# A change to a kernel

A Trainium2 kernel in raw Bass. Each change is traced through the code before it is run; then its result is given, and at the end why.

## The inputs

From the reference program:

~~~python
kernel_name = 'mk_xattn_ffn_d2_seqx_r8_7f0c51'
~~~

The reference program's inputs, by name, type and shape:

~~~text
x: float32 [32, 128, 128]
ctx_1024: float32 [32, 77, 128]
mask_1x1xSxS2_ik0: int32 [1, 1, 128, 77]
L0_xattn_wq: float32 [1024, 128]
L0_xattn_wk: float32 [256, 128]
L0_xattn_wv: float32 [256, 128]
L0_xattn_wo: float32 [128, 1024]
L0_xattn_q_norm_w: float32 [64]
L0_xattn_k_norm_w: float32 [64]
L0_ffn_wg: float32 [8, 128]
L0_ffn_w1: float32 [8, 256, 128]
L0_ffn_w3: float32 [8, 256, 128]
L0_ffn_w2: float32 [8, 128, 256]
L1_xattn_w_q: float32 [128, 128]
L1_xattn_w_k: float32 [128, 128]
L1_xattn_w_v: float32 [128, 128]
L1_xattn_w_o: float32 [128, 128]
L1_ffn_wqkv: float32 [2, 128, 1536]
L1_ffn_q_scale: float32 [2, 64]
L1_ffn_k_scale: float32 [2, 64]
L1_ffn_wo: float32 [2, 512, 128]
L1_ffn_ln_g: float32 [2, 128]
L1_ffn_ln_b: float32 [2, 128]
L1_ffn_w1: float32 [2, 128, 682]
L1_ffn_b1: float32 [2, 682]
L1_ffn_w2: float32 [2, 341, 128]
L1_ffn_b2: float32 [2, 128]
~~~

## The kernel

This version passes the check below. Parts that the changes do not touch are left out, as marked.

~~~python
from contextlib import ExitStack
import numpy as np
import concourse.bass as bass
from concourse import mybir
F32 = mybir.dt.float32
F32R = mybir.dt.float32r
BF16 = mybir.dt.bfloat16
I32 = mybir.dt.int32
U32 = mybir.dt.uint32
ALU = mybir.AluOpType
ACT = mybir.ActivationFunctionType
AX = mybir.AxisListType
NB = 32
T = 128
D = 128
SK = 77
# ... lines 17 to 20 left out
DEPTH, HL, DL = 2, 8, 64
WINDOW = 64
# ... lines 23 to 26 left out
ST = 8
# ... lines 28 to 38 left out
class It:
# ... lines 40 to 42 left out
    def b(self, lag):
        if self.static and not 0 <= self.i - lag < self.n:
            return None
        return self.i - lag
    def m(self, lag, size):
        return (self.phase - lag) % size
    def seen(self, lag):
        return not self.static or self.i >= lag
    def upto(self, lag, base=0):
        last = min(self.i - lag, self.n - 1) if self.static else self.i - lag
        return last + base + 1
# ... lines 54 to 72 left out
def past(b):
    return type(b) is not int or b >= 0
def nth(n, j, k):
    return (n - 1) * k + j
def count(b, j=1, k=1, base=0):
    return (b + base) * k + j
def program(nc, out, x_in, ctx_in, mask_in, wq0_in, wkv0_in, wo0_in, nrm0_in, wg_in, w1e_in, w3e_in, w2e_in,
            l1_in, wqkv_in, qks_in, wol_in, lng_in, w1l_in, b1l_in, w2l_in,
            ident_in, band_in, rot_in, keyi_in, head_in):
    with ExitStack() as ctx:
# ... lines 83 to 86 left out
        def at(name, shape, dt=F32):
            size = 2 if dt == BF16 else 4
            for n in shape[1:]:
                size *= n
            t = nc.alloc_sbuf_tensor_at(name, shape, dt, offset=room[0])
            room[0] += (size + 31) // 32 * 32
            assert room[0] <= nc.sbuf_usable_end, name
            return t
        R = [ctx.enter_context(nc.psum_tensor(f"slot{i}", [128, 2, 512], F32)) for i in range(4)]
        def bank(k):
            return R[k // 2][:, k % 2, :]
        X = at("X", [128, NB, D])
# ... lines 99 to 167 left out
        st = at("st", [128, ST, 6])
# ... lines 169 to 190 left out
        H2 = at("H2", [128, NB, D])
# ... lines 192 to 204 left out
        a["sqk"] = at("a_sqk", [128, 256])
        a["kr"] = at("a_kr", [128, 256])
# ... lines 207 to 210 left out
        a["rq"] = at("a_rq", [128, 2, 16])
        a["rk"] = at("a_rk", [128, 4])
        a["kn"] = at("a_kn", [128, 4, 2, 64])
        a["v"] = at("a_vt", [128, 4, 256])
        a["kb"] = at("a_kb", [128, 2, 4, 2 * SK])
# ... lines 216 to 222 stand in the diff
        a["rc"] = at("a_rc", [128, 16])
        a["pT"] = at("a_pT", [128, 16, 128])
# ... lines 225 to 284 left out
        def S(name):
            if name not in made:
                made[name] = sem(name)
            return made[name]
        def load(e):
# ... lines 290 to 295 left out
            e.dma_start(X[:, 0:NB // 2, :], x_in[:, 0:half].rearrange("p (b d) -> p b d", d=D)).then_inc(S("x0_in"), 16)
# ... lines 297 to 312 left out
        def split_act(e):
# ... lines 314 to 318 left out
            for k in range(4):
                e.activation(bandb[:, k, :], band[:], ACT.Copy).then_inc(S("high"), 1)
# ... lines 321 to 324 left out
        def split_expert_act(e, n):
            e.wait_ge(S(f"stage{n}_in"), 32)
            e.activation(half_of_experts(w13[0], n), staged_experts(n), ACT.Copy).then_inc(S("high"), 1)
# ... lines 328 to 331 left out
        def split_dve(e):
# ... lines 333 to 338 left out
            e.memset(a["kb"][:], 0.0).then_inc(S("const"), 1)
# ... lines 340 to 346 left out
            e.tensor_tensor(a["wqk"][:], nrm0[:, 0:1], nrm0[:, 1:2], ALU.mult).then_inc(S("const"), 1)
# ... lines 348 to 351 left out
        def first_stats(e, n):
            b = n * ST
            e.wait_ge(S(f"x{2 * b // NB}_in"), 16)
            for u in range(ST):
                e.bn_stats(st[:, u, :], X[:, b + u, :]).then_inc(S("stat0"), 1)
            for u in range(ST):
                e.wait_ge(S("stat0"), b + u + 1)
                e.bn_aggr(agg[:, u, :], st[:, u, :]).then_inc(S("stat"), 1)
# ... lines 360 to 376 left out
        def rows(ap, b):
            return ap[:, bass.ds(b, 1), :]
        def apart(e):
            e.sem_inc(S("apart"), 1)
# ... lines 381 to 386 left out
        def a_tensor(e):
# ... lines 388 to 390 left out
            def router(it):
                b5, b6 = it.b(5), it.b(6)
# ... lines 393 to 399 stand in the diff
                    e.wait_ge(S("r_v"), count(b6, 4, 4))
                    e.wait_ge(S("r_M"), count(b6))
                    e.wait_ge(S("r_Ms"), count(b6))
                    e.matmul(R[0][:, 0, 160:192], upper[:], r_["M"][:].rearrange("p a b -> p (a b)"), start=True, stop=False)
                    for j in range(GB):
                        for k in range(j):
                            e.matmul(R[0][:, 0, 160 + NE * j:168 + NE * j], onesb[:], r_["M"][:, k, :], start=False, stop=False)
                        mm = e.matmul(R[0][:, 0, 160 + NE * j:168 + NE * j], onesb[:], r_["Ms"][:, half_of(it, 6), :],
                                      start=False, stop=(j == GB - 1))
                    mm.then_inc(S("r_pf"), 4)
                if b5 is not None:
                    e.wait_ge(S("r_v"), count(b5, 1, 4))
                    e.transpose(R[0][:, 0, 0:128], r_["xn"][:, it.m(5, 8), :], ident[:]).then_inc(S("r_p"), 1)
            def logits(it):
                b = it.b(5)
                if b is not None:
                    e.wait_ge(S("r_v"), count(b, 2, 4))
                    e.matmul(R[0][:, 0, 128:128 + NE], r_["xT"][:], wg[:], start=True, stop=True).then_inc(S("r_p"), 1)
            def turned(it, half):
                b, slot = it.b(3), (2, 3)[half]
                if half == 0:
                    if it.seen(3):
                        e.wait_ge(S("ac_expa"), it.upto(3))
                else:
                    if it.seen(3):
                        e.wait_ge(S("ac_expb"), it.upto(3))
                e.wait_ge(S(("ac_na", "ac_nb")[half]), count(b))
                for c in range(8):
# ... lines 428 to 434 stand in the diff
                        e.wait_ge(S("ac_v"), it.upto(1))
                    if it.static:
                        if it.seen(2):
                            e.wait_ge(S("a_qTe"), it.upto(2))
                        if it.seen(4):
                            e.wait_ge(S("ac_oTe"), it.upto(4))
# ... lines 441 to 457 stand in the diff
                    if routed and it.b(5) is not None:
                        e.wait_ge(S("r_v"), count(it.b(5), 4, 4))
# ... lines 460 to 465 left out
            def body(it):
                b = it.b(2)
                if b is not None:
                    if it.seen(4):
                        e.wait_ge(S("ac_oTe"), it.upto(4))
# ... lines 471 to 477 stand in the diff
                    mm.then_inc(S("a_qT"), 1)
                b = it.b(1)
                if b is not None:
                    p = it.m(1, 2)
                    if it.seen(5):
# ... lines 483 to 513 stand in the diff
                                e.wait_ge(S("ac_pTa"), it.upto(3))
# ... lines 515 to 541 stand in the diff
                    mm.then_inc(S("a_pj"), 1)
                output(it)
# ... lines 544 to 576 left out
        def a_scalar(e):
            def body(it):
                b = it.b(2)
                if b is not None:
                    e.wait_ge(S("a_qT"), count(b))
                    e.activation(a["qT"][:].rearrange("p (a c) t -> p a (c t)", a=2), R[1][:], ACT.Copy).then_inc(S("a_qTe"), 1)
                b = it.b(1)
                if b is not None:
                    e.wait_ge(S("a_pj"), count(b, 1, 3))
# ... lines 586 to 591 stand in the diff
                    e.activation(a["pT"][0:SK, 0:8, :].rearrange("p (a c) t -> p a (c t)", a=2), R[2][0:SK, :, :], ACT.Copy)\
# ... lines 593 to 601 stand in the diff
                        e.wait_ge(S("a_qT"), count(b - 1))
                    e.activation(a["q"][:].rearrange("p (a b) -> p a b", a=2), R[0][:], ACT.Copy).then_inc(S("a_ev"), 1)
                b = it.b(2)
                if b is not None:
                    e.wait_ge(S("a_nma"), count(b))
                    exponentials(e, a, 2, 0, 4, SK, S("ac_expa"), a["rq"][:, it.m(2, 2), :])
                if it.static and it.i == NB + 2:
                    e.activation(g_["s"][:, 0, 0:2], eps[:, 0, :], ACT.Silu)
                b = it.b(3)
                if b is not None:
# ... lines 612 to 617 stand in the diff
                    exponentials(e, a, 3, 1, 4, SK, S("ac_expb"), a["rq"][:, it.m(2, 2), :])
                if it.static and 2 <= it.i <= 3:
# ... lines 620 to 630 left out
        def exponentials(e, t, slot, half, nbank, nk, done, scale=None, head=lambda h: h):
            for k in range(2 * nbank):
                h = 2 * nbank * half + k
                i = e.activation(t["p"][:, h, :], R[slot][:, k // nbank, nk * (k % nbank):nk * (k % nbank) + nk], ACT.Exp,
                                 bias=t["nm"][:, h:h + 1], scale=1.0 if scale is None else scale[:, head(h):head(h) + 1])
            i.then_inc(done, 1)
        def normalize(e, t, h, nk):
            p = t["p"][:, h, :]
            return e.tensor_tensor(p, p, t["rc"][:, h].unsqueeze(2).to_broadcast([128, h.stop - h.start, nk]), ALU.mult)
        def layernorm(e, src, dst, b, m):
            return e.tensor_scalar(dst[:, m:m + 1, :], rows(src, b), mv[:, bass.ds(b, 1), 0:1].rearrange("p a b -> p (a b)"),
                                   rs[:, bass.ds(b, 1)], ALU.subtract, ALU.mult)
        def a_vector(e):
            e.wait_ge(S("rs"), 1)
            def largest(b, it, half, slot):
# ... lines 646 to 655 stand in the diff
            def chosen(b):
                e.wait_ge(S("r_v"), count(b, 4, 4))
                e.tensor_copy(r_["id"][:, bass.ds(b - 3, GB), :], r_["ix"][:, :, 0:2]).then_inc(S("r_g"), 4)
                e.tensor_tensor(r_["dl"][:, bass.ds(b - 3, GB)], r_["mx"][:, :, 1], r_["mx"][:, :, 0], ALU.subtract)\
# ... lines 660 to 666 left out
            def places(b, h, p):
# ... lines 668 to 670 left out
                e.tensor_reduce(r_["red"][:], r_["M"][:].rearrange("p a b -> p b a"), AX.X, ALU.add).then_inc(S("r_g"), 4)
# ... lines 672 to 678 left out
                e.tensor_reduce(r_["pr"][:, bass.ds(b - 3, GB), :], r_["t"][:], AX.X, ALU.add).then_inc(S("r_g"), 16)
                e.wait_ge(S("r_g"), after_group(b, 8))
                e.tensor_copy(r_["ps"][:, p, :, :], r_["pr"][:, bass.ds(b - 3, GB), :]).then_inc(S("r_at"), 4)
            def tables(h):
# ... lines 683 to 688 left out
                e.tensor_reduce(w["nt"][:], w["gt"][:], AX.X, ALU.add).then_inc(S("h_"), 1)
                e.wait_ge(S("h_"), 9 * h + 1)
                e.tensor_tensor(w["cm"][:], order[:], w["nt"][:].unsqueeze(1).to_broadcast([128, NE, NE]), ALU.mult).then_inc(S("h_"), 1)
                e.wait_ge(S("h_"), 9 * h + 2)
                e.tensor_reduce(w["cu"][:], w["cm"][:], AX.X, ALU.add).then_inc(S("h_"), 1)
# ... lines 694 to 697 left out
                e.tensor_reduce(w["et"][:], w["ge"][:], AX.X, ALU.add).then_inc(S("h_"), 1)
            def tables_rest(h):
                w = h_
                n = slice(NT * h, NT * h + NT)
                e.tensor_tensor(w["gn"][:], w["ge"][:], w["nt"][:].unsqueeze(1).to_broadcast([128, NT, NE]), ALU.mult).then_inc(S("h_"), 1)
                e.wait_ge(S("h_"), 9 * h + 6)
                e.tensor_reduce(w["st"][:], w["gn"][:], AX.X, ALU.add).then_inc(S("h_"), 1)
                e.tensor_scalar(table["expert"][:, n], w["et"][:], float(NE - 1), None, ALU.min).then_inc(S("r_tab"), 1)
                e.wait_ge(S("h_"), 9 * h + 7)
                e.tensor_tensor(w["of"][:], tile[:], w["st"][:], ALU.subtract).then_inc(S("h_"), 1)
                e.wait_ge(S("h_"), 9 * h + 8)
                e.tensor_scalar(w["of"][:], w["of"][:], 128.0, None, ALU.mult).then_inc(S("h_"), 1)
# ... lines 710 to 718 left out
            def answers(h):
# ... lines 720 to 729 left out
                e.tensor_reduce(w["sh"][:], w["eq"][:], AX.X, ALU.add).then_inc(S("r_w"), 1)
# ... lines 731 to 733 left out
            def sums(b, half):
                h = slice(8 * half, 8 * half + 8)
                e.wait_ge(S(("ac_expa", "ac_expb")[half]), count(b))
                e.tensor_reduce(a["sum"][:, h], a["p"][:, h, :], AX.X, ALU.add).then_inc(S("a_sum"), 1)
                e.wait_ge(S("a_sum"), count(b, 1 + 2 * half, 4))
                e.reciprocal(a["rc"][:, h], a["sum"][:, h]).then_inc(S("a_sum"), 1)
            def row_normed(it):
                b5 = it.b(5)
                if b5 is not None:
                    e.wait_ge(S("ac_rs"), count(b5))
                    if past(b5 - 8):
                        e.wait_ge(S(f"r_sc{it.m(5, 8)}"), 4 * (b5 - it.m(5, 8)))
                    apart(e)
                    layernorm(e, X, r_["xn"], b5, it.m(5, 8)).then_inc(S("r_v"), 1)
            def row_turned(it):
                b5 = it.b(5)
                if b5 is not None:
                    e.wait_ge(S("r_p"), count(b5, 1, 2))
                    e.tensor_copy(r_["xT"][:], R[0][:, 0, 0:128]).then_inc(S("r_v"), 1)
            def row_chosen(it):
                b5, m = it.b(5), it.m(5, 4)
                if b5 is not None:
                    e.wait_ge(S("r_p"), count(b5, 2, 2))
                    apart(e)
                    e.max(r_["mx"][:, m, :], R[0][:, 0, 128:128 + NE]).then_inc(S("r_v"), 1)
                    e.wait_ge(S("r_v"), count(b5, 3, 4))
                    apart(e)
                    e.max_index(r_["ix"][:, m, :], r_["mx"][:, m, :], R[0][:, 0, 128:128 + NE]).then_inc(S("r_v"), 1)
# ... lines 762 to 769 left out
            def second_half(it):
                b = it.b(3)
                if b is not None:
                    e.wait_ge(S("ac_PTb"), count(b))
                    e.tensor_copy(a["pT"][0:SK, 8:16, :].rearrange("p (a c) t -> p a (c t)", a=2), R[3][0:SK, :, :])\
                        .then_inc(S("ac_pTb"), 1)
            def added(it):
                b = it.b(4)
                if b is not None:
                    e.wait_ge(S("ac_wo"), count(b))
                    e.tensor_tensor(rows(X, b), rows(X, b), R[0][:, 0:1, 0:128], ALU.add).then_inc(S("ac_add"), 1)
            def measured(it):
                b = it.b(4)
                if b is not None:
                    e.wait_ge(S("ac_add"), count(b))
                    apart(e)
                    e.bn_stats(st[:, 0, :], rows(X, b)).then_inc(S("ac_bn"), 1)
                    stats_tail(e, b, S("ac_bn"), S("ac_ag"), S("ac_ve"))
            def body(it):
# ... lines 789 to 809 stand in the diff
                group_placed(it)
                group_chosen(it)
                b = it.b(2)
                if b is not None:
                    largest(b, it, 1, 3)
                b = it.b(1)
                if b is not None:
                    e.wait_ge(S("a_var"), count(b, 3, 4))
                    if past(b - 1):
                        e.wait_ge(S("a_rq"), count(b - 1))
                    e.tensor_scalar(a["vvq"][:], a["ssq"][:], 1.0 / DH0, RMS_EPS, ALU.mult, ALU.add)\
                        .then_inc(S("a_var"), 1)
# ... lines 822 to 824 left out
                b = it.b(0)
                if b is not None:
# ... lines 827 to 832 stand in the diff
                                    a["xT"][0][:, it.m(0, 2), :].bitcast(F32), ALU.subtract).then_inc(S("ac_xl"), 1)
# ... lines 834 to 850 stand in the diff
                        split_expert_dve(e, it.i - 2)
                    if it.i < NB // ST - 1:
# ... lines 853 to 858 left out
            def shares():
# ... lines 860 to 864 left out
                e.tensor_tensor(r_["w"][:, 1, :], r_["dn"][:], r_["w"][:, 0, :], ALU.mult).then_inc(S("r_w"), 1)
# ... lines 866 to 896 left out
        def stats_tail(e, b, bn, ag, vs, k=1, j=0, base=0):
            e.wait_ge(bn, count(b, j + 1, k, base))
            apart(e)
            e.bn_aggr(agg[:, 0, :], st[:, 0, :]).then_inc(ag, 1)
            e.wait_ge(ag, count(b, j + 1, k, base))
            e.tensor_tensor(rows(mv, b), agg[:, 0:1, :], eps[:, 0:1, :], ALU.add).then_inc(vs, 1)
        def root(e, b):
            apart(e)
            return e.tensor_tensor(rs[:, bass.ds(b, 1)], mv[:, bass.ds(b, 1), 1:2].rearrange("p a b -> p (a b)"),
                                   nhalf[:, 0:1], ALU.pow)
# ... lines 907 to 910 left out
        def scatter(e, it):
            b = it.b(10)
            if b is not None:
                j = it.m(10, GB)
                e.wait_ge(S("r_at"), b + (GB - j))
                apart(e)
                for k in range(2):
                    e.indirect_dma_start(xs[half_of(it, 10)][:, :],
                                         bass.IndirectOffsetOnAxis(ap=r_["ps"][:, it.m(10, 8) // GB, j, k:k + 1], axis=0),
                                         r_["xn"][:, it.m(10, 8), :], None).then_inc(S(f"r_sc{it.m(10, 8)}"), 16)
        def a_pool(e):
            e.wait_ge(S("ctx_in"), 16)
# ... lines 923 to 962 stand in the diff
                if h == 0:
                    e.wait_ge(S("cleared1"), 16)
            pipeline(e, NB, 16, 8, body, [A_PART], cleared)
        def split_context(e, t, it, b):
            m = it.m(0, 4)
            if past(it.i - 4):
                e.wait_ge(S("a_pj"), count(it.i - 4, 2, 3))
            e.tensor_copy(t["c"][0][:, m:m + 1, :], rows(ctx_sb, b)).then_inc(S("ac_ch"), 1)
            e.wait_ge(S("ac_ch"), count(b))
            apart(e)
            e.tensor_tensor(t["c"][1][:, m:m + 1, :], rows(ctx_sb, b), t["c"][0][:, m:m + 1, :].bitcast(F32),
                            ALU.subtract).then_inc(S("ac_cl"), 1)
        LAST = SEG * NT - 1
        def first_batch(it, lag, upto=0):
            return it.static and 0 <= it.i - lag <= upto
        def tile_bank(it):
            return bank(1) if it.static else bank(it.m(0, 2))
        def b_tensor(e):
            t = g_
            expert_of = [e.alloc_register(f"expert_of{j}") for j in range(8)]
            def body(it):
                b = it.b(0)
                if b is not None:
                    m = it.m(0, 4)
# ... lines 987 to 992 stand in the diff
                    else:
                        e.wait_ge(S("b_xl"), count(b - 2))
# ... lines 995 to 997 left out
                if b is not None:
# ... lines 999 to 1002 left out
                    if past(b - 2):
# ... lines 1004 to 1034 left out
        def b_scalar(e):
            t = g_
            def body(it):
                b = it.b(0)
                if b is not None:
# ... lines 1040 to 1043 left out
                    e.activation(t["xT"][0][:, q, :], tile_bank(it)[:, 0:128], ACT.Copy).then_inc(S("b_xh"), 1)
# ... lines 1045 to 1050 left out
                if b is not None:
# ... lines 1052 to 1055 left out
                    e.activation(t["gT"][:, q, :, :].rearrange("p a b -> p (a b)"), bank(4 + q)[:, 0:256], ACT.Copy).then_inc(S("b_gT"), 1)
# ... lines 1057 to 1081 left out
        def b_sync(e):
# ... lines 1083 to 1106 left out
            def between(part):
                if part == 0:
                    routed(1)
# ... lines 1110 to 1236 left out
        def c_vector(e):
            t = c_
            e.wait_ge(S("r_w"), 11)
            def largest(b, half, slot):
                s = R[slot][:, :, 0:4 * SK].rearrange("p a (j k) -> p a j k", k=SK)
                e.wait_ge(S(("ac_Sa", "ac_Sb")[half]), count(b, base=NB))
                e.tensor_reduce(t["nm"][:, 8 * half:8 * half + 8], s, AX.X, ALU.max, negate=True)\
                    .then_inc(S(("ac_mxa", "ac_mxb")[half]), 1)
# ... lines 1245 to 1279 left out
                    e.tensor_tensor(t["kb"][0][:, it.m(3, 2), :, :], t["kh"][:].bitcast(F32).unsqueeze(1).to_broadcast([128, 4, SK]),
                                    blocks, ALU.mult)
                    e.wait_ge(S("c_sp"), count(b, 2, 3))
                    e.tensor_tensor(t["kb"][1][:, it.m(3, 2), :, :], t["kl"][:].unsqueeze(1).to_broadcast([128, 4, SK]),
                                    blocks, ALU.mult).then_inc(S("c_sp"), 1)
# ... lines 1285 to 1311 left out
        def c_pool(e):
# ... lines 1313 to 1320 left out
            def second_half(part):
                if part == 0:
                    for m in range(2):
                        e.wait_ge(S(f"b_out{m}"), 16 * SEG * NT // 4)
# ... lines 1325 to 1378 left out
        def da_tensor(e, l):
            t, B = d, NB * l
            def body(it):
# ... lines 1382 to 1385 left out
                if b is not None:
                    if it.seen(5):
                        e.wait_ge(S("d_exp"), it.upto(5, B))
# ... lines 1389 to 1394 left out
                if b is not None:
                    if it.seen(6):
                        e.wait_ge(S("d_div"), nth(it.upto(6, B), 2, 2))
# ... lines 1398 to 1402 left out
                if b is not None:
# ... lines 1404 to 1407 left out
                    if it.seen(7):
                        e.wait_ge(S("d_add"), it.upto(7, B))
# ... lines 1410 to 1412 left out
                if b is not None:
# ... lines 1414 to 1416 left out
                    for h in range(HL):
                        o = DL * (h % 2)
                        mm = e.matmul(R[2][:, h % 2, 128 * (h // 2):128 * (h // 2) + 128], t["qT"][o:o + DL, h // 2, :],
                                      t["qT"][o:o + DL, 4 + h // 2, :], start=False, stop=(h >= HL - 2))
                    mm.then_inc(S("d_S"), 1)
                b = it.b(6)
                if b is not None:
                    if it.seen(7):
                        e.wait_ge(S("d_add"), it.upto(7, B))
                    if it.seen(1):
                        e.wait_ge(S("d_hl"), it.upto(1, B))
                    e.wait_ge(S("d_div"), count(b, 2, 2, base=B))
# ... lines 1429 to 1434 stand in the diff
                    if first_batch(it, 2):
                        slot_free(e, l, 0)
                    elif past(b - 1):
# ... lines 1438 to 1444 left out
                    elif not first_batch(it, 2):
                        e.wait_ge(S("d_v"), count(b - 1, base=B))
# ... lines 1447 to 1459 stand in the diff
                    for c in range(4):
                        mm = e.matmul(R[1][:, 1, 0:128], t["oT"][:, c, :], wol[:, l, c, :], start=(c == 0), stop=(c == 3))
                    mm.then_inc(S("d_wo"), 1)
            return body
        def da_scalar(e, l):
            t, B = d, NB * l
            def body(it):
                b = it.b(4)
                if b is not None:
                    e.wait_ge(S("d_qkTp"), count(b, base=B))
                    e.activation(t["qT"][:].rearrange("p (a c) t -> p a (c t)", a=2), R[2][:], ACT.Copy).then_inc(S("d_qkT"), 1)
                b = it.b(1)
                if b is not None:
                    e.wait_ge(S("d_zT"), count(b, base=B))
                    e.activation(t["hT"][0][:, it.m(1, 2), :], z_bank(it), ACT.Copy).then_inc(S("d_hh"), 1)
                b = it.b(5)
                if b is not None:
                    e.wait_ge(S("d_PT"), count(b, base=B))
                    e.activation(t["pT"][:].rearrange("p (a c) t -> p a (c t)", a=2), R[3][:], ACT.Copy).then_inc(S("d_pT"), 1)
                b = it.b(6)
                if b is not None:
                    e.wait_ge(S("d_OT"), count(b, base=B))
                    e.activation(t["oT"][:].rearrange("p c t -> p (c t)"), R[1][:, 1, :], ACT.Copy).then_inc(S("d_oTe"), 1)
# ... lines 1483 to 1488 left out
                if b is not None:
# ... lines 1490 to 1494 left out
                    e.activation(t["sq"][:].rearrange("p (a b) -> p a b", a=2), qk_slot(it, 1)[:], ACT.Square).then_inc(S("d_sq"), 1)
                    e.wait_ge(S("d_vp"), count(b, base=B))
                    if past(b - 4):
                        e.wait_ge(S("d_PV"), count(b - 4, base=B))
# ... lines 1499 to 1501 left out
        def da_vector(e, l):
            t, B = d, NB * l
            def body(it):
# ... lines 1505 to 1520 left out
                if b is not None and l == 0:
                    if first_batch(it, 0):
                        e.wait_ge(S("ac_ch"), count(NB - 1, base=NB))
                    if it.static:
                        e.wait_ge(S("ac_rs"), count(b if b < 7 else NB - 1, base=NB))
                    e.tensor_scalar(rows(Z, b), rows(X, b), mv[:, bass.ds(b, 1), 0:1].rearrange("p a b -> p (a b)"),
                                    rs[:, bass.ds(b, 1)], ALU.subtract, ALU.mult).then_inc(S("d_zn"), 1)
# ... lines 1528 to 1536 left out
                if b is not None:
                    e.wait_ge(S("d_S"), count(b, base=B))
                    if it.seen(2):
                        e.wait_ge(S("d_v"), it.upto(2, B))
                    e.tensor_reduce(R[1][:, 0, 0:8], R[2][:].rearrange("p a (j k) -> p a j k", k=128), AX.X, ALU.max, negate=True)\
                        .then_inc(S("d_max"), 1)
                    e.wait_ge(S("d_max"), count(b, 1, 2, base=B))
                    e.tensor_tensor(t["nm"][:].rearrange("p (a j) -> p a j", a=2), R[1][:, 0, 0:8].rearrange("p (a j) -> p a j", a=2),
                                    t["r"][:, it.m(4, 4), 0:8].rearrange("p (j a) -> p a j", a=2), ALU.mult).then_inc(S("d_max"), 1)
                b = it.b(2)
                if b is not None:
                    e.tensor_reduce(t["ss"][:, p, :], t["sq"][:].rearrange("p (h d) -> p h d", d=DL), AX.X, ALU.add)\
                        .then_inc(S("d_rot"), 1)
                    e.wait_ge(S("d_rot"), count(b, 2, 3, base=B))
# ... lines 1551 to 1563 stand in the diff
                    rc = t["rc"][:].rearrange("p (a j) -> p a j", a=2)
                    e.wait_ge(S("d_PV"), count(b, base=B))
                    e.reciprocal(rc, o[:, :, :, 64]).then_inc(S("d_div"), 1)
# ... lines 1567 to 1572 stand in the diff
                    e.tensor_tensor(rows(Z, b), rows(Z, b), R[1][:, 1:2, 0:128], ALU.add).then_inc(S("d_add"), 1)
            return body
        def da_pool(e, l):
            t, B = d, NB * l
            def body(it):
                b = it.b(2)
                if b is not None:
# ... lines 1580 to 1583 left out
                    if past(b - 4):
# ... lines 1585 to 1591 left out
                if b is not None:
                    e.wait_ge(S("ac_ve"), count(b, base=B + 2 * NB))
                    root(e, b).then_inc(S("ac_rs"), 1)
            return body
        def da_sync(e, l):
# ... lines 1597 to 1599 left out
            def body(it):
# ... lines 1601 to 1603 left out
                if b is not None:
# ... lines 1605 to 1608 left out
                    if it.seen(4):
                        e.wait_ge(S("d_zT"), it.upto(4, B))
# ... lines 1611 to 1614 left out
                if b is not None:
                    s = S(f"d_h2_{it.m(6, 4)}")
                    e.wait_ge(S("d_add"), count(b, base=B))
                    e.dma_start(H2[:, bass.ds(b, 1), 0:64], Z[:, bass.ds(b, 1), 0:64]).then_inc(s, 16)
                    e.dma_start(H2[1:128, bass.ds(b, 1), 64:128], Z[0:127, bass.ds(b, 1), 64:128]).then_inc(s, 16)
# ... lines 1620 to 1822 left out
        def _(pool):
            start_pool(pool)
            a_pool(pool)
            steps_of_c, halves, second_half = c_pool(pool)
# ... lines 1827 to 1859 left out
        for half in range(2):
# ... lines 1861 to 1866 left out
def constants():
# ... lines 1868 to 1871 left out
    half = np.arange(0, DL, 2, dtype=np.float32)
    freqs = (t.astype(np.float32)[:, None] * (1.0 / np.float32(10000.0) ** (half / DL)).astype(np.float32)[None]).astype(np.float64)
    base = (half + 0.4 * DL) / (1.4 * DL)
    scale = base[None, :].astype(np.float64) ** ((t - T // 2) / float(WINDOW // 2))[:, None]
    cos, sin = np.cos(freqs), np.sin(freqs)
    both = lambda x, y: np.concatenate([x, y], axis=-1)
# ... lines 1878 to 1897 left out
~~~

## The check

Each version is built for the chip and then run in the instruction-level simulator with its race detector on. The run must end, and the outputs must be finite and agree with the reference within bounds. A version can fail by a data race, a semaphore race, a deadlock, NaN or inf, wrong values, a read of memory that it has not written, or a refusal by the build. The simulator fills memory that was never written with NaN and refuses most reads of bytes that still belong to an earlier tile. The race detector takes semaphore waits and drains, with what follows from them, as order. Queue order serves between TensorE's matmuls and transposes, except in the row-tile case below; on another engine it does not order a compute instruction's write after an earlier compute instruction's read, whatever the distance. It also counts as data races, when nothing orders them, two engines on one PSUM bank and 32-partition quadrant, reads included; two matmuls from different row tiles of one tiling mode into one bank and quadrant; and two Pool instructions in which different Q7 cores both read or both write the same 16 partitions, the cores being counted from each operand's start partition. A wait on an engine's compute instruction covers its earlier compute instructions. Most reads of SBUF or PSUM bytes last written under another tensor's name are refused, padding included.

## Change 1, to the kernel above

~~~diff
--- before.py
+++ after.py
@@ -216,7 +216,6 @@
         a["wqk"] = at("a_wqk", [128, 1])
         a["q"] = at("a_q", [128, 1024])
         a["qT"] = at("a_qT", [128, 8, 128])
-        a["mx"] = at("a_mx", [128, 16])
         a["nm"] = at("a_nm", [128, 16])
         a["p"] = at("a_p", [128, 16, SK])
         a["sum"] = at("a_sum", [128, 16])
@@ -393,7 +392,7 @@
                 if b5 is None and b6 is None:
                     return
                 if it.seen(1):
-                    e.wait_ge(S("a_ev"), nth(it.upto(1), 3, 3))
+                    e.wait_ge(S("a_ev"), nth(it.upto(1), 4, 4))
                 if it.static:
                     e.wait_ge(S("ac_add"), it.upto(5))
                 if b6 is not None and it.m(6, GB) == 3:
@@ -428,7 +427,7 @@
                     h = 8 * half + 4 * (c // 4) + 2 * (c % 2) + c // 2 % 2
                     mm = e.transpose(R[slot][0:SK, c // 4, 128 * (c % 4):128 * (c % 4) + 128], a["p"][:, h, :], ident[:])
                 mm.then_inc(S(("ac_PTa", "ac_PTb")[half]), 1)
-            def values(it):
+            def values(it, between=None):
                 b = it.b(3)
                 if b is not None:
                     if it.seen(1):
@@ -441,17 +440,21 @@
                     e.wait_ge(S("ac_pTa"), count(b))
                     e.wait_ge(S("ac_pTb"), count(b))
                     for g in range(HK0):
+                        if g == 2 and between is not None:
+                            between()
                         for odd in range(2):
                             mm = e.matmul(R[1][64 * odd:64 * odd + 64, g // 2, 256 * (g % 2):256 * (g % 2) + 256],
                                           a["v"][0:SK, it.m(3, 4), DH0 * g:DH0 * g + DH0],
                                           a["pT"][0:SK, 4 * g + 2 * odd:4 * g + 2 * odd + 2, :].rearrange("p a b -> p (a b)"),
                                           start=True, stop=True)
                     mm.then_inc(S("ac_PV"), 1)
+                elif between is not None:
+                    between()
             def output(it, routed=True):
                 b = it.b(4)
                 if b is not None:
                     if it.seen(1):
-                        e.wait_ge(S("a_ev"), nth(it.upto(1), 3, 3))
+                        e.wait_ge(S("a_ev"), nth(it.upto(1), 4, 4))
                     if it.static:
                         if it.seen(5):
                             e.wait_ge(S("ac_add"), it.upto(5))
@@ -471,7 +474,7 @@
                     if it.static:
                         if it.seen(2):
                             e.wait_ge(S("ac_v"), it.upto(2))
-                    e.wait_ge(S("a_ev"), count(b, 3, 3))
+                    e.wait_ge(S("a_ev"), count(b, 4, 4))
                     for c in range(8):
                         mm = e.transpose(R[1][:, c // 4, 128 * (c % 4):128 * (c % 4) + 128],
                                          a["q"][:, 128 * c:128 * c + 128], ident[:])
@@ -483,31 +486,31 @@
                         e.wait_ge(S("ac_add"), it.upto(5))
                     if it.static:
                         if it.seen(2):
-                            e.wait_ge(S("a_ev"), nth(it.upto(2), 3, 3))
+                            e.wait_ge(S("a_ev"), nth(it.upto(2), 4, 4))
                     if it.seen(1):
                         e.wait_ge(S("ac_xl"), it.upto(1))
                     if it.seen(2):
                         e.wait_ge(S("a_kTe"), it.upto(2))
+                        e.wait_ge(S("a_kTo"), it.upto(2))
                     e.wait_ge(S("ac_xl"), count(b))
                     for h in range(2):
                         mm = passes(e, R[0][:, h, :], [x[:, p, :] for x in a["xT"]],
                                     [w[:, 512 * h:512 * h + 512] for w in wq0])
                     mm.then_inc(S("a_pj"), 1)
-                b = it.b(3)
-                if b is not None:
-                    for half in range(2):
-                        turned(it, half)
-                b = it.b(1)
-                if b is not None:
                     if it.seen(2):
                         e.wait_ge(S("a_qTe"), it.upto(2))
                     e.wait_ge(S("ac_cl"), count(b))
                     passes(e, R[1][0:SK, 0, :], [c[:, it.m(1, 4), :] for c in a["c"]], [w[:] for w in wkv0])\
                         .then_inc(S("a_pj"), 1)
+                b = it.b(3)
+                if b is not None:
+                    for half in range(2):
+                        turned(it, half)
                 b = it.b(2)
                 if b is not None:
                     e.wait_ge(S("a_qTe"), count(b))
                     e.wait_ge(S("a_kTe"), count(b))
+                    e.wait_ge(S("a_kTo"), count(b))
                     for half, slot in ((0, 2), (1, 3)):
                         if half == 0:
                             if it.seen(3):
@@ -515,27 +518,23 @@
                         else:
                             if it.seen(3):
                                 e.wait_ge(S("ac_pTb"), it.upto(3))
-                        if half == 1:
-                            router(it)
                         for k in range(4):
                             c = 4 * half + k
                             mm = e.matmul(R[slot][:, k // 2, 2 * SK * (k % 2):2 * SK * (k % 2) + 2 * SK],
                                           a["qT"][:, c, :], a["kb"][:, it.m(2, 2), c // 2, :], start=True, stop=True)
                         mm.then_inc(S(("ac_Sa", "ac_Sb")[half]), 1)
-                else:
-                    router(it)
-                logits(it)
-                values(it)
+                router(it)
+                values(it, lambda: logits(it))
                 if it.b(0) is not None or it.b(1) is not None:
                     if it.seen(1):
-                        e.wait_ge(S("a_ev"), nth(it.upto(1), 3, 3))
+                        e.wait_ge(S("a_ev"), nth(it.upto(1), 4, 4))
                 b = it.b(0)
                 if b is not None:
                     e.wait_ge(S("ac_xn"), count(b))
                     e.transpose(R[0][:, 1, 384:512], a["xn"][:, it.m(0, 2), :], ident[:]).then_inc(S("ac_xTp"), 1)
                 b = it.b(1)
                 if b is not None:
-                    e.wait_ge(S("a_k"), count(b, 3, 3))
+                    e.wait_ge(S("a_k"), count(b, 2, 2))
                     for c in range(4):
                         mm = e.transpose(R[0][:, 1, SK * c:SK * c + SK],
                                          a["kn"][0:SK, c, :, :].rearrange("p a b -> p (a b)"), ident[0:SK, 0:SK])
@@ -586,6 +585,12 @@
                     if past(b - 1):
                         e.wait_ge(S("a_var"), count(b - 1, 3, 4))
                     e.activation(a["sq"][:].rearrange("p (a b) -> p a b", a=2), R[0][:], ACT.Square).then_inc(S("a_ev"), 1)
+                b = it.b(1)
+                if b is not None:
+                    e.wait_ge(S("a_pj"), count(b, 2, 3))
+                    if past(b - 1):
+                        e.wait_ge(S("a_var"), count(b - 1, 1, 4))
+                    e.activation(a["sqk"][0:SK, :], R[1][0:SK, 0, 0:256], ACT.Square).then_inc(S("a_ev"), 1)
                 b = it.b(3)
                 if b is not None:
                     e.wait_ge(S("ac_PTa"), count(b))
@@ -593,9 +598,8 @@
                         .then_inc(S("ac_pTa"), 1)
                 b = it.b(1)
                 if b is not None:
-                    e.wait_ge(S("a_pj"), count(b, 2, 3))
                     if past(b - 1):
-                        e.wait_ge(S("a_k"), count(b - 1, 3, 3))
+                        e.wait_ge(S("a_k"), count(b - 1, 2, 2))
                     e.activation(a["kr"][0:SK, :], R[1][0:SK, 0, 0:256], ACT.Copy).then_inc(S("a_ev"), 1)
                     e.activation(a["v"][0:SK, it.m(1, 4), :], R[1][0:SK, 0, 256:512], ACT.Copy).then_inc(S("ac_v"), 1)
                     if past(b - 1):
@@ -612,6 +616,11 @@
                     e.wait_ge(S("ac_PV"), count(b))
                     e.activation(a["oT"][:, it.m(3, 2), :, :].rearrange("p (a c) t -> p a (c t)", a=2), R[1][:], ACT.Copy)\
                         .then_inc(S("ac_oTe"), 1)
+                b = it.b(1)
+                if b is not None:
+                    e.wait_ge(S("a_pj"), count(b, 3, 3))
+                    e.activation(a["kb"][64:128, it.m(1, 2), :, SK:2 * SK], R[0][64:128, 1, 0:4 * SK].rearrange("p (g k) -> p g k", k=SK),
+                                 ACT.Copy, scale=a["wqk"][64:128, 0:1]).then_inc(S("a_kTo"), 1)
                 b = it.b(2)
                 if b is not None:
                     e.wait_ge(S("a_nmb"), count(b))
@@ -646,10 +655,11 @@
                 s = R[slot][:, :, 0:4 * SK].rearrange("p a (j k) -> p a j k", k=SK)
                 h = slice(8 * half, 8 * half + 8)
                 e.wait_ge(S(("ac_Sa", "ac_Sb")[half]), count(b))
-                e.tensor_reduce(a["mx"][:, h], s, AX.X, ALU.max, negate=True).then_inc(S(("ac_mxa", "ac_mxb")[half]), 1)
+                mx = R[slot][:, 0, 4 * SK:4 * SK + 8]
+                e.tensor_reduce(mx, s, AX.X, ALU.max, negate=True).then_inc(S(("ac_mxa", "ac_mxb")[half]), 1)
                 e.wait_ge(S("a_rq"), count(b))
                 e.wait_ge(S(("ac_mxa", "ac_mxb")[half]), count(b))
-                e.tensor_tensor(a["nm"][:, h], a["mx"][:, h], a["rq"][:, it.m(2, 2), h], ALU.mult)\
+                e.tensor_tensor(a["nm"][:, h], mx, a["rq"][:, it.m(2, 2), h], ALU.mult)\
                     .then_inc(S(("a_nma", "a_nmb")[half]), 1)
             def after_group(b, n):
                 return (b - 3) * 8 + 4 * n
@@ -789,21 +799,23 @@
                 b = it.b(0)
                 if b is not None:
                     layernorm(e, X, a["xn"], b, it.m(0, 2)).then_inc(S("ac_xn"), 1)
-                second_half(it)
-                row_normed(it)
-                b = it.b(2)
-                if b is not None:
-                    largest(b, it, 0, 2)
-                row_turned(it)
-                b = it.b(1)
-                if b is not None:
-                    e.wait_ge(S("a_k"), count(b, 1, 3))
+                b = it.b(1)
+                if b is not None:
+                    e.wait_ge(S("a_ev"), count(b, 2, 4))
                     e.tensor_reduce(a["ssk"][0:SK, :], a["sqk"][0:SK, :].rearrange("p (h d) -> p h d", d=DH0),
                                     AX.X, ALU.add).then_inc(S("a_var"), 1)
                     e.wait_ge(S("a_var"), count(b, 1, 4))
                     e.tensor_scalar(a["vvk"][0:SK, :], a["ssk"][0:SK, :], 1.0 / DH0, RMS_EPS, ALU.mult, ALU.add)\
                         .then_inc(S("a_var"), 1)
-                    e.wait_ge(S("a_ev"), count(b, 1, 3))
+                row_normed(it)
+                second_half(it)
+                b = it.b(2)
+                if b is not None:
+                    largest(b, it, 0, 2)
+                row_turned(it)
+                b = it.b(1)
+                if b is not None:
+                    e.wait_ge(S("a_ev"), count(b, 1, 4))
                     e.tensor_reduce(a["ssq"][:], a["sq"][:].rearrange("p (h d) -> p h d", d=DH0), AX.X, ALU.add)\
                         .then_inc(S("a_var"), 1)
                 row_chosen(it)
@@ -827,6 +839,7 @@
                     e.wait_ge(S("ac_xTp"), count(b))
                     if it.b(1) is not None:
                         e.wait_ge(S("a_pj"), count(it.b(1), 3, 3))
+                        e.wait_ge(S("a_kTo"), count(it.b(1)))
                     e.tensor_copy(a["xT"][0][:, it.m(0, 2), :], R[0][:, 1, 384:512]).then_inc(S("ac_xh"), 1)
                     e.wait_ge(S("ac_xh"), count(b))
                     e.tensor_tensor(a["xT"][1][:, it.m(0, 2), :], R[0][:, 1, 384:512],
@@ -834,17 +847,12 @@
                 b = it.b(1)
                 if b is not None:
                     e.wait_ge(S("a_pj"), count(b, 3, 3))
-                    for odd in range(2):
-                        o = slice(64 * odd, 64 * odd + 64)
-                        i = e.tensor_scalar(a["kb"][o, it.m(1, 2), :, SK * odd:SK * odd + SK],
-                                            R[0][o, 1, 0:4 * SK].rearrange("p (g k) -> p g k", k=SK), a["wqk"][o, 0:1], None, ALU.mult)
-                    i.then_inc(S("a_kTe"), 1)
+                    e.tensor_scalar(a["kb"][0:64, it.m(1, 2), :, 0:SK], R[0][0:64, 1, 0:4 * SK].rearrange("p (g k) -> p g k", k=SK),
+                                    a["wqk"][0:64, 0:1], None, ALU.mult).then_inc(S("a_kTe"), 1)
                 added(it)
                 b = it.b(2)
                 if b is not None:
                     sums(b, 1)
-                    e.wait_ge(S("a_sum"), count(b, 4, 4))
-                    normalize(e, a, slice(8, 16), SK).then_inc(S("ac_nb"), 1)
                 measured(it)
                 if it.static and it.i < NB // ST:
                     if it.i >= 2:
@@ -923,40 +931,40 @@
             def body(it):
                 if it.static and it.i == 7:
                     e.wait_ge(S("cleared0"), 16)
-                b = it.b(0)
-                if b is not None:
-                    split_context(e, a, it, b)
-                b = it.b(1)
-                if b is not None:
-                    e.wait_ge(S("a_ev"), count(b, 2, 3))
-                    if past(b - 1):
-                        e.wait_ge(S("a_var"), count(b - 1, 1, 4))
-                    e.tensor_tensor(a["sqk"][0:SK, :], a["kr"][0:SK, :], a["kr"][0:SK, :], ALU.mult).then_inc(S("a_k"), 1)
-                scatter(e, it)
+                b = it.b(1)
                 if b is not None:
                     e.wait_ge(S("a_var"), count(b, 2, 4))
                     e.tensor_tensor(a["rk"][0:SK, :], a["vvk"][0:SK, :], nhalf[0:SK, 0:4], ALU.pow).then_inc(S("a_k"), 1)
-                    e.wait_ge(S("a_k"), count(b, 2, 3))
+                    e.wait_ge(S("a_ev"), count(b, 3, 4))
+                    e.wait_ge(S("a_k"), count(b, 1, 2))
                     if past(b - 1):
                         e.wait_ge(S("a_pj"), count(b - 1, 3, 3))
                     e.tensor_tensor(a["kn"][0:SK, :, :, :],
                                     a["kr"][0:SK, :].rearrange("p (h d) -> p h d", d=DH0).unsqueeze(2).to_broadcast([SK, 4, 2, DH0]),
                                     a["rk"][0:SK, :].unsqueeze(2).unsqueeze(3).to_broadcast([SK, 4, 2, DH0]),
                                     ALU.mult).then_inc(S("a_k"), 1)
+                b = it.b(0)
+                if b is not None:
+                    split_context(e, a, it, b)
+                scatter(e, it)
                 b = it.b(2)
                 if b is not None:
                     e.wait_ge(S("a_sum"), count(b, 2, 4))
                     normalize(e, a, slice(0, 8), SK).then_inc(S("ac_na"), 1)
+                b = it.b(2)
+                if b is not None:
+                    e.wait_ge(S("a_sum"), count(b, 4, 4))
+                    normalize(e, a, slice(8, 16), SK).then_inc(S("ac_nb"), 1)
+                b = it.b(4)
+                if b is not None:
+                    e.wait_ge(S("ac_ve"), count(b))
+                    root(e, b).then_inc(S("ac_rs"), 1)
                 b = it.b(1)
                 if b is not None:
                     e.wait_ge(S("a_var"), count(b, 4, 4))
                     if past(b - 2):
                         e.wait_ge(S("ac_expb"), count(b - 2))
                     e.tensor_tensor(a["rq"][:, it.m(1, 2), :], a["vvq"][:], nhalf[:, 0:16], ALU.pow).then_inc(S("a_rq"), 1)
-                b = it.b(4)
-                if b is not None:
-                    e.wait_ge(S("ac_ve"), count(b))
-                    root(e, b).then_inc(S("ac_rs"), 1)
                 if it.static and it.i < NB // ST - 1:
                     first_roots(e, it.i + 1)
             def cleared(h):
@@ -987,6 +995,7 @@
                     if first_batch(it, 0):
                         e.wait_ge(S("ac_xl"), count(NB - 1))
                         e.wait_ge(S("a_kTe"), count(NB - 1))
+                        e.wait_ge(S("a_kTo"), count(NB - 1))
                         e.wait_ge(S("split"), 4)
                     elif it.static:
                         e.wait_ge(S("b_xl"), count(b - 1))
@@ -1429,6 +1438,13 @@
                     for c in range(4):
                         mm = e.transpose(R[1][:, 1, 128 * c:128 * c + 128], t["on"][:, it.m(6, 2), 128 * c:128 * c + 128], ident[:])
                     mm.then_inc(S("d_OT"), 1)
+                b = it.b(5)
+                if b is not None:
+                    e.wait_ge(S("d_pT"), count(b, base=B))
+                    for h in range(HL):
+                        mm = e.matmul(R[3][:, h // 4, 65 * (h % 4):65 * (h % 4) + 65], t["pT"][:, 4 * (h % 2) + h // 2, :],
+                                      t["v1"][:, it.m(5, 4), h, :], start=True, stop=True)
+                    mm.then_inc(S("d_PV"), 1)
                 b = it.b(1)
                 if b is not None:
                     x = [x[:, it.m(1, 2), :] for x in t["hT"]]
@@ -1447,13 +1463,6 @@
                     if it.seen(4):
                         e.wait_ge(S("d_max"), nth(it.upto(4, B), 2, 2))
                     passes(e, v_bank(it), x, [w[:, 1024:1536] for w in wqkv[l]]).then_inc(S("d_vp"), 1)
-                b = it.b(5)
-                if b is not None:
-                    e.wait_ge(S("d_pT"), count(b, base=B))
-                    for h in range(HL):
-                        mm = e.matmul(R[3][:, h // 4, 65 * (h % 4):65 * (h % 4) + 65], t["pT"][:, 4 * (h % 2) + h // 2, :],
-                                      t["v1"][:, it.m(5, 4), h, :], start=True, stop=True)
-                    mm.then_inc(S("d_PV"), 1)
                 b = it.b(6)
                 if b is not None:
                     e.wait_ge(S("d_oTe"), count(b, base=B))
@@ -1551,13 +1560,6 @@
                     if past(it.i - 4):
                         e.wait_ge(S("d_key"), count(it.i - 4, 2, 3, base=B))
                     e.tensor_scalar(t["vv"][:, p, :], t["ss"][:, p, :], 1e-24, None, ALU.max).then_inc(S("d_rot"), 1)
-                b = it.b(7)
-                if b is not None:
-                    m = it.m(7, 4)
-                    e.wait_ge(S(f"d_h2_{m}"), 8 * (b + B) + 32 - 8 * m)
-                    apart(e)
-                    e.bn_stats(st[:, 0, :], rows(H2, b)).then_inc(S("ac_bn"), 1)
-                    stats_tail(e, b, S("ac_bn"), S("ac_ag"), S("ac_ve"), base=B + 2 * NB)
                 b = it.b(5)
                 if b is not None:
                     o = R[3][:, :, 0:260].rearrange("p a (j k) -> p a j k", k=65)
@@ -1567,6 +1569,13 @@
                     e.wait_ge(S("d_div"), count(b, 1, 2, base=B))
                     e.tensor_tensor(t["on"][:, it.m(5, 2), :].rearrange("p (a j k) -> p a j k", a=2, j=4), o[:, :, :, 0:64],
                                     rc.unsqueeze(3).to_broadcast([128, 2, 4, 64]), ALU.mult).then_inc(S("d_div"), 1)
+                b = it.b(7)
+                if b is not None:
+                    m = it.m(7, 4)
+                    e.wait_ge(S(f"d_h2_{m}"), 8 * (b + B) + 32 - 8 * m)
+                    apart(e)
+                    e.bn_stats(st[:, 0, :], rows(H2, b)).then_inc(S("ac_bn"), 1)
+                    stats_tail(e, b, S("ac_bn"), S("ac_ag"), S("ac_ve"), base=B + 2 * NB)
                 b = it.b(6)
                 if b is not None:
                     e.wait_ge(S("d_wo"), count(b, base=B))
~~~

### Trace

1. Hunks in order.
- `a["mx"]` is dropped (64 bytes per partition).
- `a_ev` goes from 3 to 4 increments per batch, and `a_k` from 3 to 2; waits in router, output, body and xT transposes are renumbered.
- `values` takes `between` (logits, run at g == 2).
- The kv projection (R[1] bank 0 of the slot) moves before `turned`; `router` moves after both score halves.
- ACT gains the Square into `sqk` and a Copy with `scale=a["wqk"][64:128]` into the odd half of `kb` (`a_kTo`).
- The row maximum goes to `R[slot][:, 0, 308:316]`.
- DVE moves the ssk/vvk block up, swaps `row_normed` and `second_half`, loses the odd `kb` half and the second `normalize`.
- Pool loses the square, gains that normalize (`ac_nb`), runs rk/kn first, and puts root before rq.
- `b_tensor` gains a `a_kTo` wait. In part d, PV moves before the qkv projection and `d_div` before the H2 statistics.

2. Counts. ACT per batch: sq, sqk, kr, q, each incrementing `a_ev`, so q of batch b sits at 4b+4. `nth(it.upto(1), 4, 4)` at static i=1 gives upto=1 and value 4; `count(b, 4, 4)` for b=0 gives 4. At i=10, upto(1)=10 and 40, which is q of batch 9. DVE ssk waits `count(b, 2, 4)` (sqk), ssq waits 1 (sq), Pool kn waits 3 (kr). `a_k`: rk is 1, kn is 2; the k transposes wait `count(b, 2, 2)`. `a_pj` stays q, kv, kT = 1, 2, 3 in tensor order. All agree.

3. Does the maximum in PSUM collide or get clobbered? Each score matmul is 154 columns wide, two per bank, so columns 0 to 307 of the 512 are used; 308 to 315 lie in the same bank. It is written by DVE as fp32, a 4-byte dtype, after `ac_Sa`, which follows all four matmuls. The multiply waits `ac_mxa` and takes one PSUM input beside `rq` in SBUF, which the Trainium skill's PSUM page allows. ACT's exponentials wait `a_nma`, after both DVE accesses. The next tensor write to slot 2 is `turned`, behind `ac_expa`. The scores had waited `ac_pTa`, so ACT's earlier evacuation is finished. Slot 3 is the same with `second_half` on DVE. Closed by `a_nma`/`a_nmb`.

4. Does the earlier kv projection overwrite live R[1] data? At i, qT of batch i-2 was just transposed there; `a_qTe` upto(2) is waited. The attention values of batch i-4 were read by oT, and body waits `ac_oTe` upto(4) at its head. Then `values` at i waits `ac_v` upto(1); `ac_v` follows sqk and kr on ACT, so all three reads of the kv bank are behind it. The next qT transposes wait q's `a_ev`, later than v on ACT. Only ACT reads R[1] among the printed readers of this part, so no second reader meets it.

5. `sqk` and its chain. ACT writes [0:77], DVE reads [0:77]. The overwrite waits `a_var` count(b-1,1,4). Is DVE's new `ssk` write ordered after its own read by vvk of b-1? ACT's sq of b waited `a_var` count(b-1,3,4), past vvk's increment 2, and sqk follows sq; the DVE wait on `a_ev` 2 therefore carries it. `vvk` over Pool's rk read of b-1: DVE waited `a_pj` 3 of b-1 in the previous trip, and the tensor there waited `a_k` 2 of b-1. `rk` over kn's read on Pool: Pool's `a_var` 2 wait descends from that same DVE wait. `kr` is guarded by `a_k` count(b-1,2,2), `kn` by `a_pj` count(b-1,3,3).

6. The split of `kb`. DVE reads R[0] bank 1 on partitions 0-63, ACT on 64-127: different quadrants, which the PSUM page says may be accessed together. DVE's xT copies read all 128 partitions of that bank; they come after `e.wait_ge(S("a_kTo"), count(it.b(1)))`. At i=0 there is no b(1), hence no ACT read. At i=32 b(0) is gone and only the two halves run. The next q projection rewrites bank 1 behind `a_kTe` and `a_kTo` upto(2), batch i-2, plus `ac_xl`. After the last batch, part b waits `a_kTo` count(31)=32 before bank(1).

7. Who wrote `kb` zeros and `wqk` before ACT uses them? DVE in `split_dve`. Its call site is left out, but if it precedes `a_vector` on DVE, ACT's wait on `a_pj` 3 of batch 0 leads through `a_k` 2 and `a_var` 2 to DVE instructions after it. Reuse of `kb[m]`: batch i-3 is read by scores at trip i-1; `a_pj` 3 at trip i is later on the tensor queue. Scores wait both `a_kTe` and `a_kTo`. A `[64,1]` per-partition scale is an operand ACTIVATE takes; input, output and scale all start at 64.

8. Pool normalize of heads 8-15: waits `a_sum` 4, reads `p` and `rc`, increments `ac_nb`; `turned` half 1 waits that. The next expb write to `p` waits `a_nmb`, from `ac_Sb`, after `turned`. The next reciprocal into `rc` waits that expb, so it follows the Pool read. Both operands are in SBUF and start at partition 0, so the cores agree.

9. Deadlock, middle trip i=10.
- Tensor: qT(8), q(9), kv(9), turned(7), scores(8), router, values(7) with logits(5), xT(10), kT(9), output(6).
- ACT: qT(8), sq(9), sqk(9), pT(7), kr, v, q, expa(8), oT(7), kTo(9), expb(8).
- DVE: xn(10), ssk(9), row_normed, second_half(7), largest(8,0), row_turned(5), ssq, row_chosen, largest(8,1), vvq, sums(8,0), xT(10), kTe(9), added, sums(8,1), measured.
- Pool: rk, kn(9), split(10), scatter, na(8), nb(8), root(6), rq(9).

`turned`(7) needs nb(7) from Pool's trip 9. kr follows pT(7), so kn waits on `turned`, which waits only on trip 9. Logits inside values needs row_turned, which needs the router transpose, issued before values; row_turned stands before DVE's waits on kT. oT needs PV, kTo needs kT, kT needs kn: acyclic. DVE's xT wait on kTo needs expa, hence `a_nma`, earlier on DVE. rq(9) is last on Pool but first needed at trip 11. nb(8) needs sums after expb(8), and expb needs only DVE work before sums. root needs `measured`, which waits nothing of Pool's later lines. No cycle.

10. Router and logits. R[0] bank 0: the router waits q's `a_ev`; row_turned reads after `r_p` 1, logits writes after `r_v` 2, row_chosen reads after `r_p` 2. The g=2,3 matmuls touch R[1], and xT touches bank 1. The relative tensor order on bank 0 is kept. With b(3) absent, `between()` still runs.

11. Part d. PV waits `d_pT`(b5); ACT issues pT after hT(b1), which waits `d_zT`. That transpose's lines are left out; the printed b(1) block starts after PV with the projections only, so zT is not in the moved-over code. The next P transposes sit behind an earlier `d_div` wait. On DVE, `d_div` waits PV, `bn_stats` waits its DMA; `st` and `agg` reuse is closed by the `ac_ag` and `ac_bn` waits, which cover earlier DVE instructions.

12. Weighing: no fault found. The riskiest new access is ACT's read of R[0] bank 1 beside DVE's full-height xT copy, closed by `e.wait_ge(S("a_kTo"), count(it.b(1)))`. Residual doubt lies in left-out lines, such as the `split_dve` call site and any unseen reader of the old counts. The forecast is a pass.

Verdict before the run: it passes the check (chance of passing: 86 in 100).

### Result

The version passed the check. It also gave the right result on a Trainium2 chip.

## Why change 1 passed

A near version failed with a data race:

~~~text
PsumBankConflict: PSUM bank conflict (core 0): Activation READ(slot0) and the earlier DVE READ(slot0) both use PSUM bank 1, partitions 64-95, and nothing orders them: the earlier instruction is DVE instruction #58 and engine Activation is only synchronized with DVE instructions through #55.
Prior Instruction I-3784 : DVE TensorCopy wait:S[a_pj]>=3 out=[dt.float32r@a_xTh_144_set+128:[[256, 128], [1, 128]]] in=[dt.float32@slot0_set+896:[[1024, 128], [1, 128]]]  update:S[ac_xh]++1
[cut]
~~~

From that version to this one:

~~~diff
--- before.py
+++ after.py
@@ -840,4 +840,5 @@
                     if it.b(1) is not None:
                         e.wait_ge(S("a_pj"), count(it.b(1), 3, 3))
+                        e.wait_ge(S("a_kTo"), count(it.b(1)))
                     e.tensor_copy(a["xT"][0][:, it.m(0, 2), :], R[0][:, 1, 384:512]).then_inc(S("ac_xh"), 1)
                     e.wait_ge(S("ac_xh"), count(b))
~~~

The place that could most easily have broken is bank 1 of `R[0]`. The change moves the odd half of `kb` to ACT, which reads `R[0][64:128, 1, 0:4 * SK]` after `a_pj` count(b, 3, 3). DVE's `xT` copies read `R[0][:, 1, 384:512]` on all 128 partitions after the same `a_pj` value. That shared wait orders both behind the tensor engine, but not against each other.

The near version lacked only `e.wait_ge(S("a_kTo"), count(it.b(1)))`. Its message names the DVE TensorCopy with `wait:S[a_pj]>=3`, input offset 896 = 512 + 384 and output offset 128. That is trip 1, with b(1) = 0. The ACT read is cut off; likely it is the `a_kTo` Copy. The two use disjoint columns, but the message counts the bank and partitions 64-95. The skill's PSUM page states the same rule: two engines on one bank and quadrant collide, reads against reads included.

With the wait, the copy needs `a_kTo` >= 1 on trip 1, so ACT's read is complete; the second `xT` read follows. DVE's `a_kTe` read covers partitions 0-63, other quadrants than ACT's. The next `q` projection waits `a_kTe` and `a_kTo`. This version passed the check and was right on a chip; no chip run of the near version is shown.

The trace in hindsight. Step 6 decided it, and step 12 named the same access and the closing line, which the near version's run confirms.

Step 9 overstates "expb needs only DVE work before sums". On ACT, expb(8) follows kTo(9), which waits `a_pj` 3, so it also needs the tensor's kT(9) and Pool's kn(9). No cycle arises, since kn(9) stands before nb(8) on Pool.

Step 7 rested on the left-out `split_dve` call site, and step 11 on left-out `zT` and P-transpose lines. The pass settles these for the simulator, along with step 12's doubt about unseen readers of the old counts.

To carry over. When part of a PSUM read moves to another engine, list the other reads of that bank and 32-partition quadrant, disjoint columns included. Check for a wait between the two readers: a common wait on the producer does not order them.
